# A change to a kernel

A Trainium2 kernel in raw Bass. Each change is traced through the code before it is run; then its result is given, and at the end why.

## The inputs

From the reference program:

~~~python
kernel_name = 'mk_prb_d1_jaxref_r8_66ae17'
_drawn_inputs = setup_inputs
def setup_inputs(seed: int=0):
    np.random.seed(seed)
    _w = jnp.asarray
    def _L0_attn_setup():
        import jax, jax.numpy as jnp
        import numpy as np
        HIDDEN = 256
        HEADS = 16
        HEAD_DIM = HIDDEN // HEADS
        NEG = -10000000000.0
        key = jax.random.key(seed)
        k1, k2, k3 = jax.random.split(key, 3)
        x = jax.random.normal(k1, (2, 256, HIDDEN), dtype=jnp.float32)
        w_qkv = jax.random.normal(k2, (HIDDEN, 3 * HIDDEN), dtype=jnp.float32) / np.sqrt(HIDDEN)
        w_out = jax.random.normal(k3, (HIDDEN, HIDDEN), dtype=jnp.float32) / np.sqrt(HIDDEN)
        return {'x': x, 'w_qkv': w_qkv, 'w_out': w_out}
    _L0_attn_in = _L0_attn_setup()
    def _L0_ffn_setup():
        import jax, jax.numpy as jnp
        import numpy as np
        BF16 = jnp.bfloat16
        E4M3 = jnp.float8_e4m3fn
        FEATURES = 256
        HIDDEN = 1024
        B, S = (4, 256)
        def _qdot(x, w, out_dtype=BF16):
            return jnp.dot(x.astype(E4M3), w.astype(E4M3), preferred_element_type=out_dtype)
        key = jax.random.key(seed)
        k1, k2, k3 = jax.random.split(key, 3)
        x = jax.random.normal(k1, (B, S, FEATURES), dtype=BF16)
        w_gating = jax.random.normal(k2, (2, FEATURES, HIDDEN), dtype=jnp.float32) / np.sqrt(FEATURES)
        w_linear = jax.random.normal(k3, (HIDDEN, FEATURES), dtype=jnp.float32) / np.sqrt(HIDDEN)
        return {'x': x, 'w_gating': w_gating, 'w_linear': w_linear}
    _L0_ffn_in = _L0_ffn_setup()
    _d = {'L0_attn_x': _L0_attn_in['x'], 'L0_attn_w_qkv': _L0_attn_in['w_qkv'], 'L0_attn_w_out': _L0_attn_in['w_out'], 'L0_ffn_w_gating': _L0_ffn_in['w_gating'], 'L0_ffn_w_linear': _L0_ffn_in['w_linear']}
    _x0 = _d['L0_attn_x']
    _d['L0_attn_x'] = jax.random.normal(jax.random.fold_in(jax.random.key(seed), 1), (16, 256, 256), dtype=_x0.dtype)
    del _x0
    return _d
def setup_inputs(seed=0):
    import zlib
    import numpy as np
    out = dict(_drawn_inputs(seed))
    spreads = {}
    factors = {}
    for name, (base, spread) in spreads.items():
        noise = np.random.default_rng([zlib.crc32(name.encode()), seed]).standard_normal(out[name].shape)
        drawn = base * np.exp(spread * noise) if base else spread * noise
        out[name] = jnp.asarray(drawn.astype(out[name].dtype))
    for name, factor in factors.items():
        out[name] = (out[name] * factor).astype(out[name].dtype)
    return out
~~~

## The kernel

This version passes the check below. Parts that the changes do not touch are left out, as marked.

~~~python
from contextlib import ExitStack
import concourse.bass as bass
from concourse import mybir
F32 = mybir.dt.float32
F32R = mybir.dt.float32r
BF16 = mybir.dt.bfloat16
FP8 = mybir.dt.float8e4
ALU = mybir.AluOpType
ACT = mybir.ActivationFunctionType
AXIS_X = mybir.AxisListType.X
P = 128
EPS = 1e-5
MASKED = -1e30
def attention_ffn(nc, x, w_qkv, w_out, w_gating, w_linear, out):
    B, S, D = x.shape
    H = 16
    DH = D // H
    HID = w_linear.shape[0]
    KD = D // P
    TILES = B * S // P
    CT = 4
    C = CT * P
    CHUNKS = TILES // CT
    J = HID // P
    QT = S // P
    HG = 4
    PAIRS = H // 2
    UNITS = 6
    GROUPS = 4
    LAST = B - 1
    NB = 4
    ROW = P // 2 - 1
    WARM_UP = 30
    Q_SCALE = DH ** -0.5
    QLO, QHI, KHI, KLO = range(4)
    x_tiles = x.rearrange("b (t p) d -> p (b t) d", p=P)
    out_tiles = out.rearrange("b (t p) d -> b p t d", p=P)
    xt_store = nc.dram_tensor("xt_store", (B, P, 2 * KD, S), F32, kind="Internal").ap()
    ctx = ExitStack()
    with ctx:
        def sb(name, shape, dt):
            return ctx.enter_context(nc.sbuf_tensor(name, shape, dt))
# ... lines 43 to 49 stand in the diff
        w_raw = sb("w_raw", [P, KD, 4 * D], F32)
        wq_part = sb("wq_part", [P, 2, KD, 4 * D], F32R)
        wg8 = sb("wg8", [P, 2, KD, HID], FP8)
        wl8 = sb("wl8", [P, J, D], FP8)
        xn = sb("xn", [P, CT, D], F32)
        xt_part = sb("xt_part", [P, 2, KD, C], F32R)
        x8 = sb("x8", [P, 2, KD, C], FP8)
        gate = sb("gate", [P, 2, C], BF16)
        act8 = sb("act8", [P, 2, J, C], FP8)
        ffn = sb("ffn", [P, 2, 2, D], BF16)
        stats = sb("stats", [P, CT, 6], F32)
        mean_var = sb("mean_var", [P, CT, 2], F32)
        var_eps = sb("var_eps", [P, CT], F32)
        rstd = sb("rstd", [P, CT], F32)
        minus_half = sb("minus_half", [P, CT], F32)
        ident = sb("ident", [P, P], F32)
# ... lines 66 to 73 stand in the diff
        y = [w_raw[:, 0, i * QT * D:(i + 1) * QT * D].rearrange("p (t d) -> p t d", t=QT) for i in range(2)]
        causal = sb("causal", [P, QT, P], BF16)
        masked = sb("masked", [P, 2, 2 * P], BF16)
        r_den = sb("r_den", [P, H], F32)
# ... lines 78 to 84 stand in the diff
        down_ps = [misc[:, 0, :], misc[:, 1, :]]
        x0_in = [sem(f"x0_in{i}") for i in range(2)]
        x_in = [sem(f"x_in{i}") for i in range(CHUNKS - 1)]
        wg_in = [sem(f"wg_in{i}") for i in range(2)]
        wl_in, wq_in = sem("wl_in"), sem("wq_in")
        wg_cast = [sem(f"wg_cast{i}") for i in range(2)]
# ... lines 91 to 99 left out
        qk_hi = [sem(f"qk_hi{i}") for i in range(2)]
        qk_lo = [sem(f"qk_lo{i}") for i in range(2)]
        v_ones, spare_made, stack_spare = sem("v_ones"), sem("spare_made"), sem("stack_spare")
        v_ready, v_done = sem("v_ready"), sem("v_done")
        stacked = [sem(f"stacked{i}") for i in range(2)]
        max_ready, max_done, max_cleared = sem("max_ready"), sem("max_done"), sem("max_cleared")
        max_turned = [sem(f"max_turned{i}") for i in range(2)]
        max_in = [sem(f"max_in{i}") for i in range(2)]
        exp_ready, exp_done = sem("exp_ready"), sem("exp_done")
        p_masked = [sem(f"p_masked{i}") for i in range(2)]
        pv_ready, o_by_q_done = sem("pv_ready"), sem("o_by_q_done")
        den_done, o_norm_done = sem("den_done"), sem("o_norm_done")
        ot_ready, ot_hi, ot_lo, ot_used = sem("ot_ready"), sem("ot_hi"), sem("ot_lo"), sem("ot_used")
        y_copied, y_done, y_summed = sem("y_copied"), sem("y_done"), sem("y_summed")
# ... lines 114 to 117 left out
        def qk_bank(b, u):
            return ps[:, 4 + (u + b) % 2, :] if b < 2 else misc[:, u, :]
        def v_bank(b):
            return ps[:, 4, :] if b == 0 else misc[:, 0 if b == 2 else 1, :]
        def by_head(w, which):
            return w.rearrange("p (g j u d) -> p g u d j", g=2, u=2, d=DH) if which < 2 else w
        def by_row(w, which):
            return w.rearrange("p (g u d j) -> p g u d j", g=2, u=2, d=DH) if which < 2 else w
        def settled(eng):
            eng.nop(nofuse=True)
        def has(b):
            return 0 <= b < B
        def turned(b, c):
            return 2 * b + c + 1
        def pv_bank(b, c):
            if 2 * b + c == 2 * LAST + 1:
# ... lines 134 to 140 stand in the diff
        def _(sp):
            def load_x(c, n, done):
                sp.dma_start(xres[:, c * CT:(c + n) * CT, :], x_tiles[:, c * CT:(c + n) * CT, :]).then_inc(done, 16)
            for i in range(2):
                half = slice(i * CT // 2, (i + 1) * CT // 2)
                sp.dma_start(xres[:, half, :], x_tiles[:, half, :]).then_inc(x0_in[i], 16)
            def load_wg(i):
                half = slice(i * HID // 2, (i + 1) * HID // 2)
                sp.dma_start(wg_raw[:, :, :, half].rearrange("p g k n -> p (g k) n"),
                             w_gating.rearrange("g (k p) n -> p (g k) n", p=P)[:, :, half]).then_inc(wg_in[i], 16)
# ... lines 151 to 153 left out
            sp.dma_start(wl_raw, w_linear.rearrange("(j p) n -> p j n", p=P)).then_inc(wl_in, 16)
            load_x(2, 1, x_in[1])
            load_x(3, 1, x_in[2])
            def store_xt(c):
                sp.wait_ge(xt_lo, KD * (c + 1))
                for i in range(C // S):
                    sp.dma_start(xt_store[bass.ds(c * (C // S) + i, 1)].rearrange("b p k s -> (b p) k s"),
                                 xt_part[:, :, :, i * S:(i + 1) * S].rearrange("p a k s -> p (a k) s").bitcast(F32)
                                 ).then_inc(xt_stored, 16)
            store_xt(0)
            sp.dma_start(w_raw[:, :, 0:3 * D], w_qkv.rearrange("(k p) n -> p k n", p=P)).then_inc(wq_in, 16)
            sp.dma_start(w_raw[:, :, 3 * D:4 * D], w_out.rearrange("(k p) n -> p k n", p=P)).then_inc(wq_in, 16)
            load_x(4, 1, x_in[3])
            def load_ahead(c):
                if c + 4 < CHUNKS:
                    load_x(c + 4, 1, x_in[c + 3])
# ... lines 170 to 177 stand in the diff
                load_ahead(c)
            def load_xs(b):
                if b >= 2:
                    sp.wait_ge(v_ready, b - 1)
                if b == 2:
                    sp.wait_ge(xt_stored, 16 * B)
                sp.dma_start(xs[b % 2][:, :, :, :].rearrange("p a k s -> p (a k) s").bitcast(F32),
                             xt_store[b]).then_inc(xs_in[b % 2], 16)
            def fill_stack(b, g):
                sp.wait_ge(qk_lo[g], b + 1)
                if b >= NB:
# ... lines 189 to 205 stand in the diff
            load_xs(1)
            store_xt(CHUNKS - 2)
            store_xt(CHUNKS - 1)
            sp.wait_ge(stack_spare, 16 * NB)
            for g in range(2):
                fill_stack(0, g)
# ... lines 212 to 228 left out
            for i in range(2):
                sp.wait_ge(y_stored[i], 16 * (B // 2))
        @block.gpsimd
        def _(pool):
            chain = [0]
            def link(ins):
                chain[0] += 1
                ins.then_inc(const_step, 1)
                pool.wait_ge(const_step, chain[0])
            nc.gpsimd.memset(minus_half[:], -0.5)
            nc.gpsimd.memset(ident[:], 0.0)
            nc.gpsimd.memset(above[:], 0.0)
            link(nc.gpsimd.memset(pick[:], 0.0))
            nc.gpsimd.affine_select(ident[:], ident[:], pattern=[[1, P]], compare_op=ALU.not_equal, fill=1.0,
# ... lines 243 to 251 left out
            def normalize(c, i):
                pool.wait_ge(rstd_done, c + 1)
                pool.wait_ge(xt_ready, KD * c)
                return nc.gpsimd.tensor_scalar(xn[:, i, :], xres[:, c * CT + i, :], mean_var[:, i, 0:1], rstd[:, i:i + 1],
                                               ALU.subtract, ALU.mult)
# ... lines 257 to 262 left out
            def split_wq(i):
                cols = slice(i * D, (i + 1) * D)
                pool.wait_ge(wq_hi_done, i + 1)
                for k in range(KD):
                    last = nc.gpsimd.tensor_tensor(by_row(wq_part[:, 1, k, cols], i), by_head(w_raw[:, k, cols], i),
                                                   by_row(wq_part[:, 0, k, cols].bitcast(F32), i), ALU.subtract)
                last.then_inc(wq_split, 1)
            def make_masks():
                for i in range(2):
                    for half in range(2):
                        part = pick[:, i, 64 * i:64 * i + 64]
                        link(nc.gpsimd.affine_select(part, part, pattern=[[1, 64]], compare_op=ALU.not_equal, fill=1.0,
                                                     base=64 * half, channel_multiplier=-1))
                for half in range(2):
                    part = above[64 * half:64 * half + 64, :]
                    last = nc.gpsimd.affine_select(part, part, pattern=[[-1, 64]], compare_op=ALU.is_ge,
                                                   fill=MASKED, base=0, channel_multiplier=1)
                    link(last)
                link(nc.gpsimd.memset(causal[:], 0.0))
                link(nc.gpsimd.affine_select(causal[:, 1, :], causal[:, 1, :], pattern=[[-1, P]], compare_op=ALU.is_ge,
# ... lines 283 to 296 stand in the diff
            for c in range(CHUNKS):
                if c >= 2:
                    add_ffn(c - 2, 1)
                if c + 2 < CHUNKS:
                    find_rstd(c + 2)
                if c == 0:
# ... lines 303 to 306 left out
                if c == 1:
                    pool.wait_ge(wq_in, 32)
                    nc.gpsimd.tensor_scalar(w_raw[:, :, 0:D], w_raw[:, :, 0:D], Q_SCALE, None, ALU.mult).then_inc(wq_scaled, 1)
# ... lines 310 to 316 left out
            def mask(b, c, ii):
                h = GROUPS * b + 2 * c + ii
                pool.wait_ge(exp_done, 2 * h + 1)
                width = 2 * P if ii else P
                diag = arena[:, 3 * c + 2 * ii, :, :].rearrange("p e (h q) -> p (e h) q", q=width)[:, :, 0:P]
                nc.gpsimd.affine_select(diag, diag, pattern=[[0, 1024 // width], [1, P]], compare_op=ALU.is_ge, fill=0.0,
                                        base=0, channel_multiplier=-1).then_inc(p_masked[c], 1)
                pool.wait_ge(exp_done, 2 * h + 2)
                diag = arena[:, 3 * c + 1, ii, :].rearrange("p (h q) -> p h q", q=2 * P)[:, :, 0:P]
                nc.gpsimd.affine_select(diag, diag, pattern=[[0, 2], [1, P]], compare_op=ALU.is_ge, fill=0.0,
# ... lines 327 to 336 stand in the diff
            mask(0, 1, 0)
            for s in range(2, B):
                mask(s - 2, 1, 1)
                mask(s - 1, 0, 0)
                mask(s - 1, 0, 1)
                if s == LAST:
                    split_ot(s - 2, 0)
                    mask(s - 1, 1, 0)
                    split_ot(s - 2, 1)
                    continue
                if has(s - 3):
                    add_x(s - 3)
                mask(s - 1, 1, 0)
                split_ot(s - 2, 0)
                split_ot(s - 2, 1)
            mask(LAST - 1, 1, 1)
            mask(LAST, 0, 0)
            add_x(LAST - 3)
# ... lines 355 to 361 stand in the diff
                return xres[:, bass.ds(c * CT + i, 1), :].rearrange("p a d -> p (a d)")
            def find_stats(c, i):
                if c == 0 and i % 2 == 0:
                    dve.wait_ge(x0_in[i // 2], 16)
                elif i == 0:
                    dve.wait_ge(x_in[c - 1], 16)
# ... lines 368 to 370 left out
            def aggregate(c):
                dve.wait_ge(stats_step, c + 1)
                settled(dve)
                for i in range(CT):
                    last = nc.vector.bn_aggr(mean_var[:, i, :], stats[:, i, :])
                last.then_inc(stats_done, 1)
            def normalize(c, i):
# ... lines 378 to 381 left out
                ins = nc.vector.tensor_scalar(xn[:, i, :], tile(c, i), mean_var[:, i, 0:1], rstd[:, i:i + 1],
                                              ALU.subtract, ALU.mult)
                if i == (1 if 1 <= c <= 2 else CT - 1):
                    ins.then_inc(xn_done, 1)
            def split_xt(c, k):
                dve.wait_ge(xt_hi, KD * c + k + 1)
                nc.vector.tensor_tensor(xt_part[:, 1, k, :], xt_ps[k][:], xt_part[:, 0, k, :].bitcast(F32),
                                        ALU.subtract).then_inc(xt_lo, 1)
            nc.vector.memset(row_max[:, :, :], 0.0).then_inc(max_cleared, 1)
# ... lines 391 to 396 left out
                normalize(0, i)
            dve.wait_ge(wg_in[0], 16)
            for i in range(2):
                part = slice(i * HID // 4, (i + 1) * HID // 4)
                nc.vector.tensor_copy(wg8[:, :, :, part], wg_raw[:, :, :, part], saturate=False).then_inc(wg_cast[0], 1)
            for i in range(CT):
# ... lines 403 to 410 stand in the diff
                settled(dve)
                nc.vector.tensor_tensor(act8[:, c % 2, j, :], up_ps[j % 2][:], gate[:, j % 2, :], ALU.mult, saturate=False).then_inc(act_done, 1)
            for j in range(J):
                multiply(0, j)
                if j == 0:
                    aggregate(1)
                if j == 1:
                    dve.wait_ge(wg_in[1], 16)
                    half = slice(HID // 2, HID)
                    nc.vector.tensor_copy(wg8[:, 1, :, half], wg_raw[:, 1, :, half], saturate=False).then_inc(wg_cast[1], 1)
# ... lines 421 to 459 left out
                    if c == CHUNKS - 1 and j in (1, 3):
                        split_qk(0, j // 2)
            for g in range(2):
                split_qk(1, g)
            def find_max(b, c, ii):
# ... lines 465 to 476 stand in the diff
                        ALU.add, ALU.max, row_max[:, c, col:col + 1])
                last.then_inc(max_done, 1)
            def turn_max(b, c):
                dve.wait_ge(max_done, 2 * (GROUPS * b + 2 * (c + 1)))
# ... lines 481 to 487 stand in the diff
                nc.vector.transpose(o_by_q, pv_bank(b, c)).then_inc(o_by_q_done, 1)
            def normalize_o(b, c):
                done = 2 * b + c + 1
                o = o_by_q.rearrange("p (k e) -> p k e", e=2 * DH)
                dve.wait_ge(o_by_q_done, done)
                nc.vector.reciprocal(r_den[:, :], o[:, :, DH]).then_inc(den_done, 1)
                dve.wait_ge(den_done, done)
                nc.vector.tensor_tensor(o_norm[:, :].rearrange("p (k u d) -> p u k d", u=2, d=DH),
                                        o.rearrange("p (u k) e -> p u k e", u=2)[:, :, :, 0:DH],
                                        r_den[:, :].rearrange("p (u k) -> p u k", u=2).unsqueeze(3).broadcast_to([P, 2, S // 32, DH]),
                                        ALU.mult).then_inc(o_norm_done, 1)
                dve.wait_ge(o_norm_done, done)
                if b >= 1:
                    dve.wait_ge(ot_lo, done - 2)
# ... lines 502 to 512 stand in the diff
                dve.wait_ge(y_stored[b % 2], 16 * (b // 2))
                nc.vector.tensor_tensor(y[b % 2][:, :, :], out_bank(b).rearrange("p (t d) -> p t d", t=QT),
                                        xres[:, b * QT:(b + 1) * QT, :], ALU.add).then_inc(y_summed, 1)
            find_max(0, 0, 0)
            find_max(0, 0, 1)
# ... lines 518 to 529 left out
            for s in range(2, B):
                o_to_rows(s - 2, 0)
                find_max(s, 0, 0)
                normalize_o(s - 2, 0)
# ... lines 534 to 538 left out
                o_to_rows(s - 2, 1)
                find_max(s, 1, 0)
                normalize_o(s - 2, 1)
                find_max(s, 1, 1)
                turn_max(s, 1)
            for c in range(2):
                o_to_rows(LAST - 1, c)
# ... lines 546 to 556 stand in the diff
            def cast_x(c, k):
                act.wait_ge(xt_ready, KD * c + k + 1)
                settled(act)
                nc.scalar.copy(x8[:, c % 2, k, :], xt_ps[k][:], saturate=False).then_inc(x8_done, 1)
            def round_xt(c, k):
                if c >= 1 and k == 0:
                    act.wait_ge(xt_stored, 16 * (C // S) * c)
                nc.scalar.copy(xt_part[:, 0, k, :], xt_ps[k][:]).then_inc(xt_hi, 1)
# ... lines 565 to 569 left out
            def copy_ffn(c, i):
# ... lines 571 to 573 left out
                nc.scalar.copy(ffn[:, i], down_ps[i].rearrange("p (t d) -> p t d", t=2)).then_inc(ffn_done, 1)
            def round_wq(i):
                if i == 0:
                    act.wait_ge(wq_scaled, 1)
                cols = slice(i * D, (i + 1) * D)
                for k in range(KD):
                    last = nc.scalar.copy(by_row(wq_part[:, 0, k, cols], i), by_head(w_raw[:, k, cols], i))
                last.then_inc(wq_hi_done, 1)
            def copy_qk(b, g):
                act.wait_ge(qk_ready[g], b + 1)
                if b == 0:
# ... lines 585 to 592 stand in the diff
                    act.wait_ge(v_ones, 3)
                else:
                    act.wait_ge(pv_ready, 2 * (b - 2))
                nc.scalar.copy(v_aug[b % 3][:, :, :, 0:DH], v_bank(b).rearrange("p (t h d) -> p t h d", t=QT, h=H)).then_inc(v_done, 1)
            def exponent(b, c, ii):
                h = GROUPS * b + 2 * c + ii
                act.wait_ge(exp_ready, 2 * h + 1)
                if b >= 1 and ii == 0:
                    act.wait_ge(pv_ready, 2 * (b - 1) + c + 1)
                nc.scalar.activation(arena[:, 3 * c + 2 * ii, :, :], exp_banks(b, ii)[:, 0:2, :], ACT.Exp).then_inc(exp_done, 1)
                act.wait_ge(exp_ready, 2 * h + 2)
                nc.scalar.activation(arena[:, 3 * c + 1, ii, :], exp_banks(b, ii)[:, 2, :], ACT.Exp).then_inc(exp_done, 1)
            def round_ot(b, c):
                act.wait_ge(ot_ready, 2 * b + c + 1)
# ... lines 607 to 614 stand in the diff
                    act.wait_ge(y_stored[b % 2], 16 * (b // 2))
                nc.scalar.copy(y[b % 2][:, :, :], out_bank(b).rearrange("p (t d) -> p t d", t=QT)).then_inc(y_copied, 1)
            act.wait_ge(consts, 1)
            nc.scalar.activation(gate[:, 1, 0:4], ident[:, 0:4], ACT.Gelu_apprx_tanh)
            cast_x(0, 0)
            cast_x(0, 1)
            round_xt(0, 0)
            round_xt(0, 1)
            def cast_wl(i):
                rows = slice(2 * i, 2 * i + 2)
                act.wait_ge(wl_in, 16)
                nc.scalar.copy(wl8[:, rows, :], wl_raw[:, rows, :], saturate=False).then_inc(wl_cast, 1)
            for j in range(J):
                gelu(0, j)
                if j == 2:
                    half = slice(HID // 2, HID)
                    act.wait_ge(wg_in[1], 16)
                    nc.scalar.copy(wg8[:, 0, :, half], wg_raw[:, 0, :, half], saturate=False).then_inc(wg_cast[1], 1)
# ... lines 633 to 665 left out
            nc.scalar.activation(gate[:, 1, 0:4], ident[:, 0:4], ACT.Exp)
# ... lines 667 to 673 left out
            for s in range(2, B):
# ... lines 675 to 682 left out
                if has(s - 3):
                    copy_y(s - 3)
                round_ot(s - 2, 0)
                exponent(s - 1, 1, 0)
                round_ot(s - 2, 1)
            exponent(LAST - 1, 1, 1)
            exponent(LAST, 0, 0)
# ... lines 690 to 696 stand in the diff
        def _(pe):
            def transpose_x(c, k):
                if k == 0:
                    pe.wait_ge(xn_done, c + 1)
                if 1 <= c <= 2 and k == 0:
                    pe.wait_ge(xn_by_pool, c)
                if c >= 1:
                    pe.wait_ge(xt_lo, KD * (c - 1) + k + 1)
                for i in range(CT):
                    last = nc.tensor.transpose(xt_ps[k][:, i * P:(i + 1) * P], xn[:, i, k * P:(k + 1) * P], ident[:])
                last.then_inc(xt_ready, 1)
            pe.wait_ge(consts, 1)
            def keep_warm(n):
                for i in range(n):
                    nc.tensor.transpose(gate_ps[1][:, 0:P], ident[:], ident[:])
# ... lines 712 to 715 left out
            def gate_up(c, j):
# ... lines 717 to 725 left out
                for k in range(KD):
                    last = nc.tensor.matmul(gate_ps[j % 2][:], wg8[:, 0, k, j * P:(j + 1) * P], x8[:, c % 2, k, :],
                                            start=(k == 0), stop=(k == KD - 1))
                last.then_inc(gate_ready, 1)
# ... lines 730 to 732 left out
                for k in range(KD):
                    last = nc.tensor.matmul(up_ps[j % 2][:], wg8[:, 1, k, j * P:(j + 1) * P], x8[:, c % 2, k, :],
                                            start=(k == 0), stop=(k == KD - 1))
                last.then_inc(up_ready, 1)
            def down(c, piece):
# ... lines 738 to 745 left out
                for j in range(J // 2 * late, J // 2 * (late + 1)):
                    last = nc.tensor.matmul(down_ps[i][:, t * D:(t + 1) * D], act8[:, c % 2, j, tok:tok + P], wl8[:, j, :],
                                            start=(j == 0), stop=(j == J - 1))
                if piece % 4 == 3:
                    last.then_inc(down_ready, 1)
            TERMS = [(a, z, kt) for a, z in ((0, 0), (0, 1), (1, 0)) for kt in range(KD)]
            def project_qk(b, u):
                if u == 0:
                    pe.wait_ge(xs_in[b % 2], 16 * (b // 2 + 1))
                for s in range(2):
                    col = s * D + u * P
                    for i, (a, z, kt) in enumerate(TERMS):
                        last = nc.tensor.matmul(qk_bank(b, u)[:, s * S:(s + 1) * S], wq_part[:, a, kt, col:col + P],
                                                xs[b % 2][:, z, kt, :], start=(i == 0), stop=(i == len(TERMS) - 1))
                last.then_inc(qk_ready[u], 1)
            def project_v(b):
                for t in range(QT):
                    for i, (a, z, kt) in enumerate(TERMS):
                        last = nc.tensor.matmul(v_bank(b)[:, t * D:(t + 1) * D], xs[b % 2][:, z, kt, t * P:(t + 1) * P],
                                                wq_part[:, a, kt, 2 * D:3 * D], start=(i == 0), stop=(i == len(TERMS) - 1))
                last.then_inc(v_ready, 1)
            for c in range(CHUNKS):
                for j in range(J):
# ... lines 769 to 780 left out
                    if c == CHUNKS - 1 and j == 4:
                        pe.wait_ge(qk_lo[0], 1)
                        project_v(0)
                    if c == CHUNKS - 1 and j == 6:
                        pe.wait_ge(qk_lo[1], 1)
# ... lines 786 to 790 left out
            def put_mask(bank, rows, heads, i):
                width = 512 // heads
                first = width - P + 64 * i
                nc.tensor.matmul(max_ps[:, bank, :].rearrange("p (h k) -> p h k", k=width)[:, :, first:first + 64],
                                 pick[rows, i, :], above[rows, :].unsqueeze(1).broadcast_to([64, heads, 64]),
                                 start=(i == 0), stop=False, skip_group_check=True)
            def scores(maxima, exps):
                if maxima:
                    b, c, ii = maxima
                    g = GROUPS * b + 2 * c + ii
                    st = stack[b % NB]
                    if g >= 1:
                        pe.wait_ge(max_done, 2 * g - 1)
                    heads, width = (2, 2 * P) if ii else (4, P)
                    for i in range(2):
                        for u in range(2):
                            put_mask(u, slice(64 * u, 64 * u + 64), heads, i)
                    if ii == 0:
                        pe.wait_ge(stacked[c], 48 * (b + 1))
                    for i in range(heads):
# ... lines 811 to 818 stand in the diff
                    eb, ec, ei = exps
# ... lines 820 to 826 stand in the diff
                        pe.wait_ge(exp_done, 2 * h - (3 if eb == LAST else 1))
                    heads, width, kt = (2, 2 * P, 0) if ei else (4, P, 1)
                    for i in range(heads):
# ... lines 830 to 837 stand in the diff
                    pe.wait_ge(max_done, 2 * g)
                if exps and eb == LAST:
                    pe.wait_ge(exp_done, 2 * h - 2)
                elif exps and h >= 1:
                    pe.wait_ge(exp_done, 2 * h)
                for i in range(2):
# ... lines 844 to 854 stand in the diff
                if exps:
                    last_exp.then_inc(exp_ready, 1)
            def times_v(b, c):
                va = v_aug[b % 3]
                pe.wait_ge(p_masked[c], GROUPS * (b + 1))
                if c == 0:
                    pe.wait_ge(v_done, b + 1)
                for u in range(2):
                    for kt in range(QT):
                        for i in range(HG):
                            if kt == 0:
                                cols = arena[:, 3 * c + 1 + i // 2, u, i % 2 * S:(i % 2 + 1) * S]
                            else:
                                cols = arena[:, 3 * c, u, i * P:(i + 1) * P]
                            last = nc.tensor.matmul(pv_bank(b, c)[32 * i:32 * i + 32, u * S + kt * P:(u + 1) * S],
                                                    va[:, kt, 2 * (HG * c + i) + u, :], cols,
                                                    start=(kt == 0), stop=(kt == QT - 1), tile_position=(0, 32 * i),
                                                    skip_group_check=True)
                last.then_inc(pv_ready, 1)
            def project_out(b, c):
# ... lines 875 to 881 stand in the diff
            def project_last(c):
                for z, waits in ((0, ot_hi), (1, ot_lo)):
# ... lines 884 to 890 stand in the diff
            pe.wait_ge(act_done, J * CHUNKS)
            pe.wait_ge(spare_made, 1)
            for g in range(2):
                pe.wait_ge(qk_lo[g], 2)
            scores((0, 0, 0), None)
            for piece in range(J // 2, J):
# ... lines 897 to 906 left out
            pe.wait_ge(qk_lo[0], 3)
            project_v(2)
            scores((1, 0, 1), (0, 0, 0))
            pe.wait_ge(qk_lo[1], 3)
            for i in range(6):
                nc.tensor.transpose(misc[:, 1, 0:P], ident[:], ident[:])
# ... lines 913 to 916 left out
            for s in range(2, B):
                scores((s, 0, 0), (s - 2, 1, 1))
                if has(s + 1):
                    pe.wait_ge(o_by_q_done, turned(s - 2, 0))
# ... lines 921 to 924 left out
                pe.wait_ge(*((qk_lo[0], s + 2) if has(s + 1) else (o_by_q_done, turned(s - 2, 0))))
                times_v(s - 2, 1)
                scores((s, 1, 0), (s - 1, 0, 1))
                if has(s + 1):
                    pe.wait_ge(qk_lo[1], s + 2)
                    project_v(s + 1)
                if has(s - 3):
                    pe.wait_ge(o_by_q_done, turned(s - 2, 1))
                    for c in range(2):
                        project_out(s - 3, c)
                scores((s, 1, 1), (s - 1, 1, 0))
                pe.wait_ge(*((y_copied, s - 2) if s >= 3 else (o_by_q_done, turned(s - 2, 1))))
                times_v(s - 1, 0)
            scores(None, (LAST - 1, 1, 1))
            scores(None, (LAST, 0, 0))
            scores(None, (LAST, 0, 1))
# ... lines 941 to 962 stand in the diff
    import numpy as _np
    import concourse.bacc as _bacc
    from concourse import mybir as _mybir
    from concourse.bass_utils import run_bass_kernel_spmd as _run
    nc = _bacc.Bacc("TRN2", target_bir_lowering=False, num_devices=1)
    arrays, args = {}, []
# ... lines 969 to 979 left out
~~~

## The check

Each version is built for the chip and then run in the instruction-level simulator with its race detector on. The run must end, and the outputs must be finite and agree with the reference within bounds. A version can fail by a data race, a semaphore race, a deadlock, NaN or inf, wrong values, a read of memory that it has not written, or a refusal by the build. The simulator fills memory that was never written with NaN and refuses most reads of bytes that still belong to an earlier tile. The race detector takes semaphore waits and drains, with what follows from them, as order. Queue order serves between TensorE's matmuls and transposes, except in the row-tile case below; on another engine it does not order a compute instruction's write after an earlier compute instruction's read, whatever the distance. It also counts as data races, when nothing orders them, two engines on one PSUM bank and 32-partition quadrant, reads included; two matmuls from different row tiles of one tiling mode into one bank and quadrant; and two Pool instructions in which different Q7 cores both read or both write the same 16 partitions, the cores being counted from each operand's start partition. A wait on an engine's compute instruction covers its earlier compute instructions. Most reads of SBUF or PSUM bytes last written under another tensor's name are refused, padding included.

## Change 1, to the kernel above

~~~diff
--- before.py
+++ after.py
@@ -43,7 +43,7 @@
         def sem(name):
             return ctx.enter_context(nc.semaphore(name))
         xres = sb("xres", [P, TILES, D], F32)
-        stack = [sb(f"stack{i}", [P, PAIRS, 2, S], F32R) for i in range(NB)]
+        stack = [sb(f"stack{i}", [P, PAIRS, QT, 2, P], F32R) for i in range(NB)]
         arena = sb("arena", [P, UNITS, 2, 512], F32)
         wg_raw = arena[:, :, :, :].rearrange("p n e b -> p (n e b)")[:, 0:2 * KD * HID].rearrange("p (g k n) -> p g k n", g=2, k=KD)
         wl_raw = arena[:, :, :, :].rearrange("p n e b -> p (n e b)")[:, 2 * KD * HID:2 * KD * HID + J * D].rearrange("p (j n) -> p j n", j=J)
@@ -66,8 +66,8 @@
         pick = sb("pick", [P, 2, P], BF16)
         above = sb("above", [P, P // 2], BF16)
         xs = [sb(f"xs{i}", [P, 2, KD, S], F32R) for i in range(2)]
-        qk_part = sb("qk_part", [P, 2, 4, S], F32R)
-        spare = qk_part[0:2 * DH, 0, 0:2, :].bitcast(F32)
+        qk_part = sb("qk_part", [P, 2, QT, 4, P], F32R)
+        spare = qk_part[0:2 * DH, 0, 0, :, :].bitcast(F32).rearrange("p (t a) s -> p t a s", a=2)
         v_aug = [sb(f"v_aug{i}", [P, QT, H, 2 * DH], F32) for i in range(3)]
         row_max = sb("row_max", [P, 2, 32], F32)
         max_rows = sb("max_rows", [P, 2, 32], F32)
@@ -78,7 +78,7 @@
         o_by_q = xn[:, 0:2, :].rearrange("p t s -> p (t s)")
         ot_raw = xn[:, 2:4, :]
         o_norm = w_raw[:, 1, 0:S]
-        ot_part = xt_part[:, :, :, 0:S]
+        ot_part = [xt_part[:, :, :, i * S:(i + 1) * S] for i in range(2)]
         ps = ctx.enter_context(nc.psum_tensor("ps", [P, 8, 512], F32))
         gate_ps, up_ps, xt_ps = [ps[:, i, :] for i in (0, 1)], [ps[:, i, :] for i in (2, 3)], [ps[:, i, :] for i in (4, 5)]
         max_ps, misc = ps[:, 3:6, :], ps[:, 6:8, :]
@@ -134,7 +134,7 @@
                 return ps[:, 5, :]
             return misc[:, 1 if 2 * b + c >= 2 * LAST - 1 else 0, :]
         def out_bank(b):
-            return ps[:, 3, :] if b == LAST else misc[:, 0, :]
+            return ps[:, 3, :] if b == LAST else ps[:, 4, :] if b == LAST - 1 else misc[:, 0, :]
         def exp_banks(b, ii):
             return ps[:, 3:6, :] if b == LAST and ii == 0 else ps[:, 0:3, :]
         @block.sync
@@ -170,8 +170,8 @@
                 if c == 2:
                     sp.wait_ge(spare_made, 1)
                 if c >= 2:
-                    sp.dma_start(stack[c - 2][3:P:4, :, :, :].rearrange("p j a s -> p j (a s)").bitcast(F32),
-                                 spare[:, :, :].rearrange("p a s -> p (a s)").unsqueeze(1).broadcast_to([2 * DH, PAIRS, 2 * S])
+                    sp.dma_start(stack[c - 2][3:P:4, :, :, :, :].rearrange("p j t a s -> p j (t a s)").bitcast(F32),
+                                 qk_part[0:2 * DH, 0, 0, :, :].bitcast(F32).rearrange("p a s -> p (a s)").unsqueeze(1).broadcast_to([2 * DH, PAIRS, 2 * S])
                                  ).then_inc(stack_spare, 16)
             for c in range(1, CHUNKS - 2):
                 store_xt(c)
@@ -189,17 +189,15 @@
                     sp.wait_ge(exp_ready, 2 * (GROUPS * (b - NB) + 2 * (g + 1)))
                 half = slice(4 * g, 4 * g + 4)
                 for slot, parts in enumerate((slice(QHI, KLO), slice(QHI, KLO + 1, 2), slice(QLO, KLO, 2))):
-                    sp.dma_start(stack[b % NB][slot:P:4, half, :, :].bitcast(F32),
-                                 qk_part[:, g, parts, :].bitcast(F32)).then_inc(stacked[g], 16)
+                    sp.dma_start(stack[b % NB][slot:P:4, half, :, :, :].bitcast(F32),
+                                 qk_part[:, g, :, parts, :].bitcast(F32)).then_inc(stacked[g], 16)
             def place_max(b, c):
                 sp.wait_ge(max_turned[c], b + 1)
                 for i in range(P // 32):
-                    for t in range(QT):
-                        first = t * P + 32 * i
-                        sp.dma_start(stack[b % NB][ROW:P:64, 4 * c:4 * c + 4, 0, first:first + 32].bitcast(F32),
-                                     max_rows[32 * i + PAIRS * t:32 * i + PAIRS * (t + 1), c, :]).then_inc(max_in[c], 16)
+                    sp.dma_start(stack[b % NB][ROW:P:64, 4 * c:4 * c + 4, :, 0, 32 * i:32 * (i + 1)].bitcast(F32),
+                                 max_rows[32 * i:32 * i + 2 * PAIRS, c, :]).then_inc(max_in[c], 16)
             def store_y(b):
-                sp.wait_ge(*((y_summed, 1) if b == LAST - 2 else (y_summed, 2) if b == LAST else (y_done, min(b + 1, LAST - 1))))
+                sp.wait_ge(*((y_summed, b - LAST + 3) if b >= LAST - 2 else (y_done, b + 1)))
                 sp.dma_start(out_tiles[b], y[b % 2][:, :, :]).then_inc(y_stored[b % 2], 16)
             sp.wait_ge(xt_stored, 16 * (B - 4))
             load_xs(0)
@@ -283,14 +281,14 @@
                                              fill=MASKED, base=0, channel_multiplier=1))
                 nc.gpsimd.memset(v_aug[2][:, :, :, :], 1.0).then_inc(v_ones, 1)
             def make_spare():
-                link(nc.gpsimd.memset(spare[:, :, :], 0.0))
+                link(nc.gpsimd.memset(spare[:, :, :, :], 0.0))
                 for u in range(2):
-                    for row, side, first, many, value in ((0, 0, 0, 64, MASKED), (0, 1, 64, 64, 1.0), (1, 0, P, 64, MASKED),
-                                                          (1, 1, P + 64, 64, 1.0), (DH - 1, 1, 0, S, -1.0)):
-                        part = spare[:, side, first:first + many]
+                    for row, t, side, first, many, value in ((0, 0, 0, 0, 64, MASKED), (0, 0, 1, 64, 64, 1.0), (1, 1, 0, 0, 64, MASKED),
+                                                             (1, 1, 1, 64, 64, 1.0), (DH - 1, 0, 1, 0, P, -1.0), (DH - 1, 1, 1, 0, P, -1.0)):
+                        part = spare[:, t, side, first:first + many]
                         last = nc.gpsimd.affine_select(part, part, pattern=[[0, many]], compare_op=ALU.not_equal, fill=value,
                                                        base=-(DH * u + row), channel_multiplier=1)
-                        if u == 0 or row < DH - 1:
+                        if u == 0 or row < DH - 1 or t == 0:
                             link(last)
                 last.then_inc(spare_made, 1)
             make_masks()
@@ -327,10 +325,10 @@
                                         base=0, channel_multiplier=-1).then_inc(p_masked[c], 1)
             def split_ot(b, c):
                 pool.wait_ge(ot_hi, 2 * b + c + 1)
-                nc.gpsimd.tensor_tensor(ot_part[:, 1, c, :], ot_raw[:, c, :], ot_part[:, 0, c, :].bitcast(F32),
+                nc.gpsimd.tensor_tensor(ot_part[b % 2][:, 1, c, :], ot_raw[:, c, :], ot_part[b % 2][:, 0, c, :].bitcast(F32),
                                         ALU.subtract).then_inc(ot_lo, 1)
             def add_x(b):
-                pool.wait_ge(y_copied, min(b + 1, LAST - 1))
+                pool.wait_ge(y_copied, b + 1)
                 nc.gpsimd.tensor_tensor(y[b % 2][:, :, :], y[b % 2][:, :, :], xres[:, b * QT:(b + 1) * QT, :], ALU.add).then_inc(y_done, 1)
             mask(0, 0, 0)
             mask(0, 0, 1)
@@ -355,7 +353,7 @@
             mask(LAST, 0, 1)
             mask(LAST, 1, 0)
             mask(LAST, 1, 1)
-            add_x(LAST - 1)
+            split_ot(LAST, 0)
         @block.vector
         def _(dve):
             def tile(c, i):
@@ -403,8 +401,8 @@
                 find_stats(1, i)
             def split_qk(b, g):
                 dve.wait_ge(qk_hi[g], b + 1)
-                nc.vector.tensor_tensor(qk_part[:, g, QLO:KLO + 1:3, :], qk_bank(b, g).rearrange("p (a s) -> p a s", a=2),
-                                        qk_part[:, g, QHI:KLO, :].bitcast(F32), ALU.subtract).then_inc(qk_lo[g], 1)
+                nc.vector.tensor_tensor(qk_part[:, g, :, QLO:KLO + 1:3, :], qk_bank(b, g).rearrange("p (a t s) -> p t a s", a=2, t=QT),
+                                        qk_part[:, g, :, QHI:KLO, :].bitcast(F32), ALU.subtract).then_inc(qk_lo[g], 1)
             def multiply(c, j):
                 dve.wait_ge(gelu_done, J * c + j + 1)
                 dve.wait_ge(up_ready, J * c + j + 1)
@@ -465,12 +463,12 @@
                 g = GROUPS * b + 2 * c + ii
                 dve.wait_ge(max_ready, 2 * g + 1)
                 heads, width = (2, 2 * P) if ii else (4, P)
-                to = row_max[:, c, 0:2 * PAIRS].rearrange("p (t u h) -> p t u h", t=QT, u=2)
+                to = row_max[:, c, 0:2 * PAIRS].rearrange("p (u h t) -> p t u h", t=QT, u=2)
                 nc.vector.tensor_reduce(to[:, ii, :, 4 - heads:4], max_ps[:, 0:2, :].rearrange("p e (h k) -> p e h k", k=width),
                                         axis=AXIS_X, op=ALU.max).then_inc(max_done, 1)
                 dve.wait_ge(max_ready, 2 * g + 2)
                 for i in range(2):
-                    col = PAIRS + 4 * ii + i
+                    col = PAIRS * ii + QT * i + 1
                     last = nc.vector.tensor_tensor_reduce(
                         masked[:, i, :], max_ps[:, 2, i * 2 * P:(i + 1) * 2 * P],
                         causal[:, :, :].rearrange("p a k -> p (a k)"), 1.0, -3e38,
@@ -481,7 +479,7 @@
                 if b == 0:
                     dve.wait_ge(max_cleared, 1)
                 if b >= 1:
-                    dve.wait_ge(max_in[c], 128 * b)
+                    dve.wait_ge(max_in[c], 64 * b)
                 nc.vector.transpose(max_rows[:, c, :], row_max[:, c, :]).then_inc(max_turned[c], 1)
             def o_to_rows(b, c):
                 dve.wait_ge(pv_ready, 2 * b + c + 1)
@@ -502,11 +500,11 @@
                 nc.vector.transpose(ot_raw[:, c, :], o_norm[:, :]).then_inc(ot_ready, 1)
             def round_o(b, c):
                 dve.wait_ge(ot_ready, 2 * b + c + 1)
-                dve.wait_ge(ot_used, 2 * b + c - 1)
-                nc.vector.tensor_copy(ot_part[:, 0, c, :], ot_raw[:, c, :]).then_inc(ot_hi, 1)
+                dve.wait_ge(ot_used, 2 * b + c - 3)
+                nc.vector.tensor_copy(ot_part[b % 2][:, 0, c, :], ot_raw[:, c, :]).then_inc(ot_hi, 1)
             def split_o(b, c):
                 dve.wait_ge(ot_hi, 2 * b + c + 1)
-                nc.vector.tensor_tensor(ot_part[:, 1, c, :], ot_raw[:, c, :], ot_part[:, 0, c, :].bitcast(F32),
+                nc.vector.tensor_tensor(ot_part[b % 2][:, 1, c, :], ot_raw[:, c, :], ot_part[b % 2][:, 0, c, :].bitcast(F32),
                                         ALU.subtract).then_inc(ot_lo, 1)
             def sum_y(b):
                 dve.wait_ge(ot_used, 2 * b + 2)
@@ -546,11 +544,13 @@
                 normalize_o(LAST - 1, c)
                 round_o(LAST - 1, c)
                 split_o(LAST - 1, c)
+            o_to_rows(LAST, 0)
+            normalize_o(LAST, 0)
             sum_y(LAST - 2)
-            for c in range(2):
-                o_to_rows(LAST, c)
-                normalize_o(LAST, c)
-                split_o(LAST, c)
+            o_to_rows(LAST, 1)
+            normalize_o(LAST, 1)
+            split_o(LAST, 1)
+            sum_y(LAST - 1)
             sum_y(LAST)
         @block.scalar
         def _(act):
@@ -585,8 +585,8 @@
                     act.wait_ge(stack_spare, 16 * NB)
                 if b >= 1:
                     act.wait_ge(stacked[g], 48 * b)
-                made = qk_bank(b, g).rearrange("p (a s) -> p a s", a=2)
-                nc.scalar.copy(qk_part[:, g, QHI:KLO, :], made).then_inc(qk_hi[g], 1)
+                made = qk_bank(b, g).rearrange("p (a t s) -> p t a s", a=2, t=QT)
+                nc.scalar.copy(qk_part[:, g, :, QHI:KLO, :], made).then_inc(qk_hi[g], 1)
             def evacuate_v(b):
                 act.wait_ge(v_ready, b + 1)
                 if b < 3:
@@ -607,8 +607,9 @@
                 if b == 0:
                     act.wait_ge(xt_stored, 16 * B)
                 else:
-                    act.wait_ge(ot_used, 2 * b + c - 1)
-                nc.scalar.copy(ot_part[:, 0, c, :], ot_raw[:, c, :]).then_inc(ot_hi, 1)
+                    if b >= 2:
+                        act.wait_ge(ot_used, 2 * b + c - 3)
+                nc.scalar.copy(ot_part[b % 2][:, 0, c, :], ot_raw[:, c, :]).then_inc(ot_hi, 1)
             def copy_y(b):
                 act.wait_ge(ot_used, 2 * b + 2)
                 if b >= 2:
@@ -690,7 +691,6 @@
             exponent(LAST, 0, 1)
             exponent(LAST, 1, 0)
             exponent(LAST, 1, 1)
-            copy_y(LAST - 1)
             round_ot(LAST, 0)
             round_ot(LAST, 1)
         @block.tensor
@@ -811,8 +811,8 @@
                         for u in range(2):
                             rows = slice(64 * u, 64 * u + ROW)
                             last = nc.tensor.matmul(max_ps[:, u, i * width:(i + 1) * width],
-                                                    st[rows, 4 * c + 4 - heads + i, 0, ii * P:(ii + 1) * P],
-                                                    st[rows, 4 * c + 4 - heads + i, 1, 0:width],
+                                                    st[rows, 4 * c + 4 - heads + i, ii, 0, :],
+                                                    st[rows, 4 * c + 4 - heads + i, 0:width // P, 1, :],
                                                     start=False, stop=(i == heads - 1), skip_group_check=True)
                     last.then_inc(max_ready, 1)
                 if exps:
@@ -820,7 +820,7 @@
                     h = GROUPS * eb + 2 * ec + ei
                     est = stack[eb % NB]
                     if ei == 0:
-                        pe.wait_ge(max_in[ec], 128 * (eb + 1))
+                        pe.wait_ge(max_in[ec], 64 * (eb + 1))
                     if eb == LAST and ei == 0:
                         pe.wait_ge(*((max_done, 2 * GROUPS * B) if ec == 0 else (exp_done, 2 * h - 3)))
                     elif h >= 1:
@@ -830,8 +830,8 @@
                         for u in range(2):
                             rows = slice(64 * u, 64 * u + ROW + 1)
                             last = nc.tensor.matmul(exp_banks(eb, ei)[:, u, i * width:(i + 1) * width],
-                                                    est[rows, 4 * ec + 4 - heads + i, 1, kt * P:(kt + 1) * P],
-                                                    est[rows, 4 * ec + 4 - heads + i, 0, kt * P:S],
+                                                    est[rows, 4 * ec + 4 - heads + i, kt, 1, :],
+                                                    est[rows, 4 * ec + 4 - heads + i, kt:QT, 0, :],
                                                     start=True, stop=True)
                     last.then_inc(exp_ready, 1)
                 if maxima and g >= 1:
@@ -844,11 +844,11 @@
                     cols = slice(i * S, (i + 1) * S)
                     if maxima:
                         rows = slice(64 * ii, 64 * ii + ROW)
-                        last_max = nc.tensor.matmul(max_ps[:, 2, cols], st[rows, 4 * c + i, 0, P:S], st[rows, 4 * c + i, 1, :],
+                        last_max = nc.tensor.matmul(max_ps[:, 2, cols], st[rows, 4 * c + i, 1, 0, :], st[rows, 4 * c + i, :, 1, :],
                                                     start=True, stop=True)
                     if exps:
                         rows = slice(64 * ei, 64 * ei + ROW + 1)
-                        last_exp = nc.tensor.matmul(exp_banks(eb, ei)[:, 2, cols], est[rows, 4 * ec + i, 1, 0:P], est[rows, 4 * ec + i, 0, :],
+                        last_exp = nc.tensor.matmul(exp_banks(eb, ei)[:, 2, cols], est[rows, 4 * ec + i, 0, 1, :], est[rows, 4 * ec + i, :, 0, :],
                                                     start=True, stop=True)
                 if maxima:
                     last_max.then_inc(max_ready, 1)
@@ -875,7 +875,7 @@
                 pe.wait_ge(ot_lo, 2 * b + c + 1)
                 for t in range(QT):
                     for i, (a, z) in enumerate(((0, 0), (0, 1), (1, 0))):
-                        last = nc.tensor.matmul(out_bank(b)[:, t * D:(t + 1) * D], ot_part[:, z, c, t * P:(t + 1) * P],
+                        last = nc.tensor.matmul(out_bank(b)[:, t * D:(t + 1) * D], ot_part[b % 2][:, z, c, t * P:(t + 1) * P],
                                                 wq_part[:, a, c, 3 * D:4 * D], start=(c == t == i == 0), stop=(c == 1 and i == 2),
                                                 skip_group_check=True)
                 last.then_inc(ot_used, 1)
@@ -884,7 +884,7 @@
                     pe.wait_ge(waits, 2 * LAST + c + 1)
                     for t in range(QT):
                         for a in range(2 - z):
-                            last = nc.tensor.matmul(out_bank(LAST)[:, t * D:(t + 1) * D], ot_part[:, z, c, t * P:(t + 1) * P],
+                            last = nc.tensor.matmul(out_bank(LAST)[:, t * D:(t + 1) * D], ot_part[LAST % 2][:, z, c, t * P:(t + 1) * P],
                                                     wq_part[:, a, c, 3 * D:4 * D], start=(c == t == z == a == 0), stop=(c == z == 1),
                                                     skip_group_check=True)
                 last.then_inc(ot_used, 1)
@@ -941,22 +941,17 @@
             pe.wait_ge(v_done, B)
             times_v(LAST - 1, 1)
             scores(None, (LAST, 1, 0))
-            pe.wait_ge(o_by_q_done, turned(LAST - 1, 0))
-            for c in range(2):
-                project_out(LAST - 2, c)
             scores(None, (LAST, 1, 1))
             pe.wait_ge(o_by_q_done, turned(LAST - 1, 1))
             times_v(LAST, 0)
-            pe.wait_ge(y_summed, 1)
             for c in range(2):
-                project_out(LAST - 1, c)
+                project_out(LAST - 2, c)
             pe.wait_ge(exp_done, 2 * (GROUPS * B - 1))
             times_v(LAST, 1)
             for c in range(2):
+                project_out(LAST - 1, c)
+            for c in range(2):
                 project_last(c)
-                if c == 0:
-                    for i in range(12):
-                        nc.tensor.transpose(ps[:, 4, 0:P], ident[:], ident[:])
 _INS = ["L0_attn_x", "L0_attn_w_qkv", "L0_attn_w_out", "L0_ffn_w_gating", "L0_ffn_w_linear"]
 _OUTS = [((16, 256, 256), "float32")]
 def kernel(**inputs):
~~~

### Trace

1. Hunks in order.
- `stack[i]` becomes `[P, PAIRS, QT, 2, P]`, `qk_part` becomes `[P, 2, QT, 4, P]`, and `spare` is a rearranged view of it.
- `ot_part` becomes two halves of `xt_part`, chosen by `b % 2`.
- `out_bank(LAST - 1)` moves from bank 6 to bank 4.
- The stack_spare DMA, `fill_stack` and `place_max` are reindexed. `place_max` issues 4 DMAs instead of 8, so `max_in` counts 64 instead of 128 per block.
- `store_y` waits on `y_summed` for b = 13, 14, 15.
- `make_spare` walks t. `split_ot` and `add_x` change, and Pool ends with `split_ot(LAST, 0)` in place of `add_x(LAST - 1)`.
- DVE: `split_qk`, `find_max`, `turn_max`, `round_o` (wait `2b+c-3`), `split_o`, and a new tail with no `split_o(LAST, 0)`.
- ACT: `copy_qk`, `round_ot` (wait `2b+c-3`), `copy_y(LAST - 1)` dropped.
- PE: operands of `scores`, `project_out` and `project_last` are reindexed, and the tail is reordered.

2. Layout of `stack` and `qk_part`. The bytes per partition are unchanged: 8·2·2·128 equals 8·2·256. In `fill_stack`, parts 1,3 sit at t·512 + {128, 384}, an even step of 256 over four runs; parts 0,2 do the same from 0; parts 1:3 give a contiguous 256 per t. The destination order is p', j, t, a, s and the source partition is 4p'+j. The order matches.

3. `spare`. `qk_part[0:32, 0, 0]` has 4·128 = 512 elements, read as (t a) s, the order of a stack row. The old column P of row 1 becomes t = 1, column 0, and row 15 is filled with -1.0 in both t. The chain links every select except u = 1, row 15, t = 1, which increments `spare_made`. This closes.

4. Maxima. `place_max` puts source rows 32i + (u, j, t), 16 rows, into partitions 63 and 127, j 0..3, t 0..1. `to` is now `"p (u h t) -> p t u h"`, which gives the same index u·8 + 2h + t. The second write has `col = PAIRS * ii + QT * i + 1`, that is u = ii, h = i, t = 1, the same entry that the old `PAIRS + 4*ii + i` named. Four DMAs of 16 give 64 per block; PE waits `64 * (eb + 1)` and `turn_max` waits `64 * b`. The counts agree.

5. `scores` operands. `st[rows, j, ii, 0, :]` is the former side 0, columns ii·128 on. `0:width // P, 1, :` is one or two runs of 128, hence width elements. `kt:QT, 0, :` gives 128 for kt = 1 and 256 for kt = 0. The element counts match the outputs.

6. Two copies of `ot_part`. Is the old reader finished before a rewrite? `project_out(b-2, c)` makes `ot_used` = 2(b-2)+c+1 = 2b+c-3, exactly the new wait. For b = 1 the half at columns 256:512 was last read by the xt stores, and ACT has already waited for `xt_stored, 16 * B` at b = 0. The data reuse closes. But the old wait of `2b+c-1` was also an order between engines, so the shared counters `ot_hi` and `ot_lo` must be traced again.

7. Who increments `ot_lo`? Pool `split_ot` for b = 0..13 gives 1..28. DVE `split_o(14, 0)` and `split_o(14, 1)` give 29 and 30. Then Pool `split_ot(15, 0)` and DVE `split_o(15, 1)` give the last two. Pool's waits `ot_hi >= 31`; DVE's waits `ot_hi >= 32`. Is the DVE increment ordered after Pool's? DVE before it: `pv_ready` 32, its own `o_by_q_done`, `den_done` and `o_norm_done`, `ot_lo >= done - 2` = 30, then `ot_hi` 32. ACT issues `round_ot(15, 1)` after `round_ot(15, 0)`, waiting on `ot_ready` 32 and `ot_used` 28. No wait on that path names Pool's `split_ot(15, 0)`.

8. The reader of that count: `project_last(0)` with z = 1 does `pe.wait_ge(ot_lo, 31)`. With 30 already present, either Pool's or DVE's increment reaches 31. If DVE's lands first, PE reads `ot_part[1][:, 1, 0, :]` while Pool may still be writing it. Could PE hold DVE back? `split_o(15, 1)` needs only `times_v(15, 1)`, and `project_last` comes after that in PE's queue, so it holds nothing back. The wait can be met by two unordered increments. The removed code made both last splits on DVE, so its own queue kept them apart.

9. The handover at b = 13/14. Formerly `round_o(14, 0)` waited `ot_used >= 27`, hence `project_out(13, 0)`, which PE issued after `times_v(14, 1)`. That one waits `p_masked[1] >= 60`, and `mask(14, 1, 1)` follows `split_ot(13, 1)` on Pool. Now it waits 25, `project_out(12, 0)`, in the s = 15 trip. `pv_ready` 29 comes from `times_v(14, 0)`, which waits `p_masked[0] >= 60`; that mask precedes `split_ot(13, 0)` on Pool. The `ot_lo >= 27` wait in `normalize_o(14, 0)` reaches only `split_ot(13, 0)`.

10. So is ACT's `round_ot(13, 1)`, `ot_hi` 28, ordered before DVE's `round_o(14, 0)`? ACT runs it after `exponent(14, 1, 0)`, and of `exp_done` PE needs only 116 before `times_v(14, 0)`, which is `exponent(14, 0, 1)`. Nothing orders them. Pool's `wait_ge(ot_hi, 28)` for `split_ot(13, 1)` can then be met by DVE's increment. This is met earlier than step 8 and is of the same kind.

11. Remaining tail. `project_out(13)` writes bank 6 after `o_by_q_done` 30, past the last read of pv(14, 0). `project_out(14)` writes bank 4 after `exp_done` 126, past `exponent(15, 1, 0)` on banks 3..5. `times_v(15, 1)` uses bank 5 and `project_last` bank 3. `sum_y(13)` needs `ot_used` 28, issued before `times_v(15, 1)`, so no cycle appears. `y_summed` 1, 2, 3 match b = 13, 14, 15, and `add_x` ends at b = 12, giving `y_done` 13.

12. Weighing. The relayout and the bank moves hold. Two shared counters lost their order: `ot_hi` around 28, where the wait was loosened to `2b+c-3`, and `ot_lo` at 31, where Pool and DVE both increment without order. The values would probably come out right in the usual timing, since Pool starts its part earlier, but the order itself is missing on every schedule. The forecast is a semaphore race, with a data race on `ot_part` as the nearest alternative name for the same fault.

Verdict before the run: it fails with a semaphore race (chance of passing: 6 in 100).

### Result

The version failed with a semaphore race.

~~~text
SemaphoreRace: DVE (I-2173) increments semaphore 170:ot_hi from 28 to 29 and is not ordered after Pool (I-977)'s wait for it >= 28, which can be met by Activation (I-3077) (incremented it to 28) and also by this update: on hardware the wait may pass after either.
~~~

## Trying a fix

Step 10 found it: DVE I-2173 is `round_o(14, 0)`, raising `ot_hi` to 29 unordered after Activation's 28, which Pool awaits. A repair can order each handed-over increment after its predecessor. The same slip on `ot_lo` at 31 (step 8) needs it too.

~~~diff
--- before.py
+++ after.py
@@ -502,6 +502,8 @@
                 dve.wait_ge(ot_ready, 2 * b + c + 1)
                 dve.wait_ge(ot_used, 2 * b + c - 3)
+                dve.wait_ge(ot_hi, 2 * b + c)
                 nc.vector.tensor_copy(ot_part[b % 2][:, 0, c, :], ot_raw[:, c, :]).then_inc(ot_hi, 1)
             def split_o(b, c):
+                dve.wait_ge(ot_lo, 2 * b + c)
                 dve.wait_ge(ot_hi, 2 * b + c + 1)
                 nc.vector.tensor_tensor(ot_part[b % 2][:, 1, c, :], ot_raw[:, c, :], ot_part[b % 2][:, 0, c, :].bitcast(F32),
~~~

DVE now raises `ot_hi` to 29 only after Activation's 28, and `ot_lo` to 29 and 32 only after Pool's 28 and 31. Both copies of `ot_part` stay. The new risk is a deadlock, but `round_ot(13, 1)`, `split_ot(13, 1)` and `split_ot(15, 0)` await only scores, exponents and DVE work issued earlier. A hidden fault in the reordered tail or a left-out line is the remaining doubt; a pass is likely. Chance of passing: 87 in 100.

The patched version passed the check.

The pass confirms the patch for the simulator; it was not run on a chip. It cures both handovers, though no run tested the `ot_lo` line alone. DVE gives up overlap with `round_ot(13, 1)` and Pool's splits. In `round_o`, a wait for `ot_lo` 28 would also order `ot_hi`. The forecast's "await only scores, exponents and DVE work" is false: `round_ot(13, 1)` awaits `ot_used` 24, and `split_ot(15, 0)`, through `round_ot(15, 0)`, 27.

## Why change 1 failed

The deciding rule is the race detector's: an increment that an earlier wait did not count must be ordered after that wait, or after the increments that it counted. Before the change, the path through `ot_used` that step 9 traces gave the first order. The patch gives the second.

A result on a chip could be wrong: the Trainium skill, "Trainium Architecture — The Big Picture", says engines synchronize only through semaphores. Should DVE land first, Pool could read `ot_part[1][:, 0, 1, :]` before its copy (not run).

The trace in hindsight. Steps 9 and 10 decided it. The result bears out the `ot_hi` fault of step 10. That step's `ot_lo` 28 remark, and the second fault of steps 7 and 8 at `ot_lo` 31, are not in the message of the failing run. By the code the patched version has neither: `split_o(14, 0)` waits `ot_lo` 28 and `split_o(15, 1)` waits 31. Its pass bears out steps 2 to 6 and 11 as far as the simulator goes.

To carry over. When a buffer is doubled and its reuse wait loosened, or an increment of a shared counter moves to another engine, check every counter that two engines increment in turn: the old wait or queue may have been all that ordered one engine's increment after a wait that does not count it, or after the increments which that wait counts.
